# A change to a kernel

A Trainium2 kernel in raw Bass. Each change is traced through the code before it is run; then its result is given, and at the end why.

## The inputs

From the reference program:

~~~python
kernel_name = 'mk_adaln_d1_jaxref_r8_2eb056'
~~~

The reference program's inputs, by name, type and shape:

~~~text
L0_attn_x: float32 [2, 1024, 128]
L0_attn_W_dq: float32 [128, 32]
L0_attn_W_uq: float32 [32, 128]
L0_attn_W_dkv: float32 [128, 32]
L0_attn_W_uk: float32 [32, 128]
L0_attn_W_uv: float32 [32, 128]
L0_attn_W_o: float32 [128, 128]
L0_ffn_Wr1: float32 [128, 32]
L0_ffn_br1: float32 [32]
L0_ffn_Wr2: float32 [32, 8]
L0_ffn_br2: float32 [8]
L0_ffn_Ws1: float32 [128, 512]
L0_ffn_bs1: float32 [512]
L0_ffn_Ws2: float32 [512, 128]
L0_ffn_bs2: float32 [128]
L0_ffn_We1: float32 [8, 128, 512]
L0_ffn_be1: float32 [8, 512]
L0_ffn_We2: float32 [8, 512, 128]
L0_ffn_be2: float32 [8, 128]
L0_c: float32 [2, 128]
L0_wmod: float32 [128, 768]
~~~

## The kernel

This version passes the check below. Parts that the changes do not touch are left out, as marked.

~~~python
from contextlib import ExitStack
import concourse.bass as bass
from concourse import mybir
ALU = mybir.AluOpType
ACT = mybir.ActivationFunctionType
AX_X = mybir.AxisListType.X
F32 = mybir.dt.float32
BF16 = mybir.dt.bfloat16
U32 = mybir.dt.uint32
I32 = mybir.dt.int32
P = 128
LOWEST = -3.0e38
# ... lines 13 to 84 left out
def attention_order(tasks):
# ... lines 86 to 90 left out
    def turn_due():
        for x in turns:
            x[0] -= 1
        while turns and turns[0][0] <= 0:
            order.append(("turn", *turns.pop(0)[1]))
    def next_max():
        turn_due()
        if maxes:
            t, k = maxes.pop(0)
            order.append(("max", t, k))
            order.extend(BETWEEN.get((t, k), []))
            if k in LAST_MAX:
                turns.append([SPLIT, (t, LAST_MAX.index(k))])
    for _ in range(AHEAD):
        next_max()
    for g in range(tasks * NU):
        order.append(("score", g // NU, g % NU))
        if (g // NU, g % NU) in LATE:
            order.append(LATE[g // NU, g % NU])
        for _ in range(MAXES_AFTER[g] if g < len(MAXES_AFTER) else 1):
            next_max()
        while group < tasks * NG:
# ... lines 113 to 117 left out
            for k in range(group % NG, group % NG + pair):
                order.append(("weigh", group // NG, k))
                if k in LAST_GROUP:
                    outs.append((g + OUT + (group // NG == tasks - 1), (group // NG, LAST_GROUP.index(k))))
            group += pair
        while outs and outs[0][0] <= g:
            order.append(("out", *outs.pop(0)[1]))
    while group < tasks * NG:
        order.append(("weigh", group // NG, group % NG))
        if group % NG in LAST_GROUP:
            outs.append((0, (group // NG, LAST_GROUP.index(group % NG))))
# ... lines 129 to 131 left out
    for i in range(ROUTED):
        order.append(("head", i, 0))
# ... lines 134 to 137 left out
        if i + 2 < len(UPS):
            order.append(UPS[i + 2])
        if 0 <= i - FIRST_DOWN < len(DOWNS):
            order.append(DOWNS[i - FIRST_DOWN])
        if i == ROUTED - 4:
            order.append(("odds", 0, 0))
        order.append(("tail", i, 0))
    return order
def unit_banks(units, turned_out):
    last_of, held, prior = {}, [], []
    last, chain, ring = False, 0, 0
    after = units.index(turned_out)
    lent = None
    for a, (kind, t, k) in enumerate(units):
# ... lines 152 to 165 left out
        held.append(b)
        prior.append(last_of.get(b))
# ... lines 168 to 173 left out
def adaln_layer(nc, x, cT, wmod, wdqT, wdkvT, wuq, wuk, wuv, wo, wr1, br1, wr2, br2,
# ... lines 175 to 206 left out
    ROWW = C + 1
    XR = 16
    ROWS = 16
    ROUND = 1.5 * 2 ** 23
    FREE = 8
    with ExitStack() as ctx:
        def sb(name, shape, dt):
            return ctx.enter_context(nc.sbuf_tensor(name, shape, dt))
        def sem(name):
# ... lines 216 to 239 left out
        after = sb("after", [P, HQ, P], BF16)
# ... lines 241 to 263 left out
        mxp = sb("mxp", [P, 2, 2, HQ, 4], F32)
        negm = sb("negm", [P, 2, HQ * 4], F32)
        negr = sb("negr", [P, 2, HQ * 4], F32)
        neg3 = sb("neg3", [P, 2, 3, HQ * 4], BF16)
        negT = sb("negT", [3 * HQ * 4, 2, P], BF16)
        osb = sb("osb", [P, 2, 512], F32)
        r1 = osb
        rden = sb("rden", [P, 2, 4, HQ], F32)
        attn = sb("attn", [P, NT, C], F32)
        xn = attn
        raw = [attn[:, 4 * k:4 * k + 4, :].rearrange("p n c -> p (n c)") for k in (2, 3)] + [
            hT[:, HALF * k:HALF * k + HALF] for k in range(2)]
        gsgn, gabs = (raw[k].rearrange("p (k b c) -> p k b c", k=2, b=B) for k in range(2))
        ones3 = pr[0:3, NBUF - 1, 0, 0:HALF // 2].bitcast(BF16)
        aT = [hT[:, 1024:1536], hT[:, 1536:2048], hT[:, 1536:2048], osb[:, 0, :]]
        sT = [[pr[:, c, f, :] for f in range(NF)] for c in range(4)]
        weights = S3[:, 0:2, :, :].rearrange("p s a n -> p (s a n)").bitcast(F32).rearrange("p (e n) -> p e n", e=NE)
        free = parts[:, :, :, :].rearrange("p a b n -> p (a b n)")
        yk = free[:, 0:4 * NT * C].bitcast(F32).rearrange("p (n k c) -> p n k c", k=2, c=C)
        late = S3[:, 2, :, :].rearrange("p a n -> p (a n)").bitcast(F32)
        acc = late[:, 0:NT * C].rearrange("p (n c) -> p n c", c=C)
        yst = late[:, 2048:2048 + ROWS * C].rearrange("p (n c) -> p n c", c=C)
        xrow = sb("xrow", [P, XR, ROWW], F32)
        xTg = sb("xTg", [P, 2, C], F32)
        yout = attn
        junk = valt[:, :, :].rearrange("p n c -> p (n c)")[:, 0:(NE + SPARE) * ROWW].rearrange("p (r c) -> p r c", c=ROWW)
        junki = junk.bitcast(I32)
        rowsk = free[:, 0:2 * 16 * ROWW].bitcast(F32).rearrange("p (g n k c) -> p g n k c", g=2, n=4, k=2)
        rowski = free[:, 0:2 * 16 * ROWW].bitcast(I32).rearrange("p (g n k c) -> p g n k c", g=2, n=4, k=2)
        wcur = vb[:, :, :, :, :].rearrange("p a j h c -> p a (j h c)")
        hid = pr[:, 4, 0:2, :]
        scales = pr[:, 0:2, :, :].rearrange("p a h (m c) -> p (a h m) c", c=P)[:, 0:24, :].rearrange(
            "p (g n k) c -> p g n k c", g=4, n=3)
        summed = [each[:, 0:3 * P] for each in (sc[:, 2, :], mx[:, 0, :], mx[:, 1, :], mx[:, 2, :])]
        h2T = hT
        r1T = free[0:33, 8192:8192 + 2 * NT * P].bitcast(F32)
        rowm = free[:, 6400:6400 + 4 * B * C].bitcast(F32).rearrange("p (k b c) -> p k b c", k=2, b=B)
        lg = sb("lg", [P, NT, NE], F32)
        gt = sb("gt", [P, NT, NE], F32)
        pg = sb("pg", [P, NT, 2], F32)
        gsm = sb("gsm", [P, NT], F32)
        top = sb("top", [P, NT, 8], F32)
        topi = sb("topi", [P, NT, 8], U32)
        topf = sb("topf", [P, NT, 2], F32)
        tw = sb("tw", [P, NT, 2], F32)
        sel = sb("sel", [P, 4, 2, 4, NE], F32)
        chosen = sb("chosen", [P, 5 * NE], BF16)
        upper = sb("upper", [P, P], BF16)
        ones = sb("ones", [P, P], BF16)
        carry = sb("carry", [P, NE], F32)
        place = sb("place", [P, 4, NE], F32)
        place1 = sb("place1", [P, 2, 4, NE], F32)
        rowi = sb("rowi", [P, 4, 2, 4], I32)
        at_e = sb("at_e", [P, NE + 1], F32)
        upto = sb("upto", [P, NE, NE], F32)
        numt = sb("numt", [P, max(TILES)], F32)
        full_e = sb("full_e", [P, NE], F32)
        more_e = sb("more_e", [P, NE], F32)
        below = sb("below", [P, NE, NE], F32)
        ends_e = sb("ends_e", [P, NE], F32)
        gap_e = sb("gap_e", [P, NE], F32)
        took_e = sb("took_e", [P, NE], F32)
        past = sb("past", [P, max(TILES), NE], F32)
        pastw = sb("pastw", [P, max(TILES), NE], F32)
        tile_e = sb("tile_e", [P, max(TILES)], F32)
        tile_q = sb("tile_q", [P, max(TILES)], F32)
        tile_i = sb("tile_i", [P, ROUTED], I32)
        tile_r = sb("tile_r", [P, ROUTED], I32)
        rowz = sb("rowz", [P, NE], I32)
        idle = sb("idle", [P, 256], F32)
        bcur = sb("bcur", [P, FREE, NF], F32)
        turned = sb("turned", [P, 2], F32)
        sh_up = sb("sh_up", [P, FF], F32)
        sh_dn = sb("sh_dn", [P, NF, C], F32)
        NH = HQ * NQ
        kd = nc.dram_tensor("k_parts", [B, NQ, DK, 3, HQ, S], BF16, kind="Internal").ap()
        qd = nc.dram_tensor("q_parts", [B, 2, 3, NQ, DK, HQ, HALF], BF16, kind="Internal").ap()
        q0 = nc.dram_tensor("first_q_parts", [2, 3, DK, HQ, HALF], BF16, kind="Internal").ap()
        xd = nc.dram_tensor("slot_rows", [(NE * REGION + SPARE) * P, ROWW], F32, kind="Internal").ap()
        yd = nc.dram_tensor("token_results", [2 * TOK + (NE + SPARE) * P, C], F32, kind="Internal").ap()
# ... lines 344 to 350 stand in the diff
            var_ready std_ready xn_ready xT_ready hT_ready qk_ready hi_ready r1_ready mid_ready lo_ready lo1_ready
            v_ready v_done aux_ready aux_free negm_ready neg3_ready score_ready exp_done
            vb_ready pv_done o_done var2_ready
            xn2_ready gx_ready up_ready dn_ready acc_done y_ready wog_ready
            act_free rowm_ready gs_ready scale0_ready scale1_ready sum_ready""".split()
        s = {n: sem(n) for n in names}
        x_in = [s[f"x_in{k}"] for k in range(4)]
        parts_out = [s["parts_out0"], s["parts_out1"]]
# ... lines 359 to 364 stand in the diff
        QK = [(b, kq, half) for b in range(B) for half in range(2) for kq in range(2)]
        qk_bank = [bank[2], oacc[:, 0, :], oacc[:, 1, :]]
        STATS = [slice(0, 4), slice(4, 8), slice(8, 16)]
        def freed(x):
            return (s["act_free"] if x in ON_ACT else s["aux_free"], FREED[x])
        def score_bank(g):
            return bank[(WIDE + (g - WIDE) % 4) % 3 if (g - WIDE) % 4 < 3 else 3] if g >= WIDE else bank[g % RING]
        def place_of(t):
            return (t + 1) % 3, t // NQ, t % NQ
        def low_done(n):
            return (s["lo1_ready"], 1) if n == 1 else (s["lo_ready"], max(n, 1))
        def load_first_q(queue, c):
            queue.wait_ge(s[f"q_out{c}"], 48)
            queue.dma_start(S3[0:CROSS, 1, 1, QW * c:QW * c + QW],
                            q0[c].rearrange("a d h n -> (a d) (h n)").unsqueeze(1).broadcast_to([3 * DK, 3, QW])
                            ).then_inc(s[f"first_in{c}"], 16)
        def part_done(part, n):
            return low_done(n) if part == 2 else ((s["hi_ready"], s["mid_ready"])[part], n + 1)
        @block.sync
        def _(sp):
            xv = x.rearrange("b (n p) c -> p (b n) c", p=P)
            def load_x(g):
                sp.dma_start(x_sb[:, 4 * g:4 * g + 4, :], xv[:, 4 * g:4 * g + 4, :]).then_inc(x_in[g], 16)
            load_x(0)
            for dst, src in ((wd_sb[:, 0, :], wdqT), (wd_sb[:, 1, :], wdkvT), (wu_sb[:, 0, :], wuq),
                             (wu_sb[:, 1, :], wuk), (wu_sb[:, 2, :], wuv)):
                sp.dma_start(dst, src).then_inc(s["wq_in"], 16)
            for g in range(1, 4):
                load_x(g)
            sp.dma_start(wo_sb[:, :], wo).then_inc(s["wo_in"], 16)
            sp.wait_ge(s["ones_ready"], 1)
            for r3 in range(3):
                sp.dma_start(S3[CROSS:CROSS + 3, r3, 0, :].rearrange("r (m n) -> r m n", n=HALF),
                             ones3.unsqueeze(1).broadcast_to([3, HQ * S // HALF, HALF])).then_inc(s["ones_out"], 16)
            def store_first(half):
                cols = slice(HALF * half, HALF * half + HALF)
                for part in range(3):
                    for kq in range(2):
                        sp.wait_ge(*part_done(part, QK.index((0, kq, half))))
                        dst = q0[half, part] if kq else kd[0, 0, :, part, :, cols]
                        sp.dma_start(dst, parts[0:HQ * DK, kq, part, cols]).then_inc(s[("k_out", f"q_out{half}")[kq]], 16)
            def store_parts(b):
                u0 = 0 if b else 1
                for part in range(3):
                    sp.wait_ge(*part_done(part, QK.index((b, 0, 1))))
                    sp.dma_start(kd[b, u0:NQ, :, part, :, :].rearrange("u d h n -> (u d) h n"),
                                 parts[DK * HQ * u0:P, 0, part, b * S:(b + 1) * S]).then_inc(parts_out[b], 16)
                for part in range(3):
                    sp.wait_ge(*part_done(part, QK.index((b, 1, 1))))
                    for c in range(2):
                        cols = slice(b * S + HALF * c, b * S + HALF * c + HALF)
                        sp.dma_start(qd[b, c, part, u0:NQ, :, :, :].rearrange("u d h n -> (u d h) n"),
                                     parts[DK * HQ * u0:P, 1, part, cols]).then_inc(parts_out[b], 16)
            def load_k(t, cols, sem):
                r3, b, u = place_of(t)
                src = kd[b, u, :, :, :, cols].rearrange("d a h n -> (d a) h n")
                for a in range(3):
                    sp.dma_start(S3[24 * a:24 * a + 24, r3, 0, :].rearrange("r (h n) -> r h n", h=HQ)[:, :, cols],
                                 src).then_inc(sem, 16)
            def load_q(t, c, sem):
                r3, b, u = place_of(t)
                for a in range(3):
                    src = qd[b, c, a, u].rearrange("d h n -> d (h n)")
                    sp.dma_start(S3[24 * a:24 * a + 24, r3, 1, QW * c:QW * c + QW],
                                 src.unsqueeze(1).broadcast_to([DK, 3, QW])).then_inc(sem, 16)
            def load(t):
                r3, b, _ = place_of(t)
                sp.wait_ge(parts_out[b], 16 * 9)
                if t >= 3:
                    sp.wait_ge(s["score_ready"], NU * (t - 2))
                load_k(t, slice(0, S), s_in[r3])
                for c in range(2):
                    load_q(t, c, s_in[r3])
            def neg_rows(t, c):
                r3, _, _ = place_of(t)
                sp.wait_ge(*freed(("turn", t, c)))
                sp.dma_start(S3[CROSS:CROSS + 3, r3, 1, QW * c:QW * c + QW].rearrange("r (s q) -> r s q", q=P),
                             negT[:, c, :]).then_inc(s["negrow"], 16)
            for c in range(2):
                store_first(c)
                sp.wait_ge(s["k_out"], 48 * c + 48)
                load_k(0, slice(HALF * c, HALF * c + HALF), s[f"first_in{c}"])
                if c:
                    load_first_q(sp, c)
            store_parts(0)
            neg_rows(0, 0)
            load(1)
            neg_rows(0, 1)
            load(2)
            for dst, src in ((wr1_sb[:, :], wr1), (br1_sb[:, :], br1), (wr2_sb[0:32, :], wr2),
                             (wr2_sb[32:33, :], br2),
                             (be2_sb[:, :, :], be2.unsqueeze(0).broadcast_to([P, NE, C])),
                             (bs2_sb[:, :], bs2.broadcast_to([P, C])),
                             (b1_sb[:, :], b1T), (sh_up[:, :], ws1),
                             (sh_dn[:, :, :], ws2.rearrange("(f p) c -> p f c", p=P))):
                sp.dma_start(dst, src).then_inc(s["w2_in"], 16)
            for t in range(1, T):
                for c in range(2):
                    neg_rows(t, c)
                    if t == 2 and c == 0:
                        store_parts(1)
                if t + 2 < T:
                    load(t + 2)
            sp.wait_ge(s["score_ready"], NU * (T - 1))
            sp.dma_start(weights[:, :, 0:FF], we1.rearrange("e c f -> c e f")).then_inc(s["ew_in"], 16)
            for f in range(NF):
                sp.dma_start(weights[:, :, FF + C * f:FF + C * f + C],
                             we2.rearrange("e (f p) c -> f p e c", p=P)[f]).then_inc(s["ew_in"], 16)
            def load_rows(i):
                phase = max(p for p in range(3) if FIRST_TILE[p] <= i)
# ... lines 475 to 481 stand in the diff
                    sp.wait_ge(y_stored[(i - XR) % ROWS], 16 * ((i - XR) // ROWS + 1))
                at = sp.value_load(tile_r[0:1, i:i + 1], min_val=0, max_val=P * (NE * REGION + SPARE - 1))
                sp.dma_start(xrow[:, i % XR, :], xd[bass.ds(at, P), :]).then_inc(rows_in[i % XR], 16)
            sp.wait_ge(s["blank_ready"], 1)
            sp.dma_start(xd[NE * REGION * P:, :].rearrange("(d p) c -> p d c", p=P),
                         junk[:, NE:, :]).then_inc(s["filled"], 16)
            for i in range(FIRST_TILE[2]):
                load_rows(i)
            sp.wait_ge(s["rowz_ready"], 1)
            for e in range(NE):
                at = sp.value_load(rowz[0:1, e:e + 1], min_val=0, max_val=P * (NE * REGION - 1))
                sp.dma_start(xd[bass.ds(at, P), :], junk[:, e, :]).then_inc(s["filled"], 16)
            for i in range(FIRST_TILE[2], ROUTED):
                load_rows(i)
            for j in range(ROWS):
                sp.wait_ge(y_stored[j], 16 * len(range(j, ROUTED, ROWS)))
            for g in range(4):
                sp.dma_start(yk[:, 4 * g:4 * g + 4, :, :],
                             yd[0:2 * TOK, :].rearrange("(p n k) c -> p n k c", n=NT, k=2)[:, 4 * g:4 * g + 4, :, :]
                             ).then_inc(yk_in[g], 16)
            yv = out.rearrange("b (n p) c -> p (b n) c", p=P)
            for g in range(4):
                sp.wait_ge(s["y_ready"], g + 1)
                sp.dma_start(yv[:, 4 * g:4 * g + 4, :], yout[:, 4 * g:4 * g + 4, :]).then_inc(s["y_out"], 16)
            sp.wait_ge(s["y_out"], 64)
        @block.gpsimd
        def _(pool):
            link = [0]
            def chained(ins):
                link[0] += 1
                ins.then_inc(s["chain_p"], 1)
                pool.wait_ge(s["chain_p"], link[0])
            chained(pool.memset(ident[:, :], 0.0))
            chained(pool.affine_select(out=ident[:, :], in_=ident[:, :], compare_op=ALU.not_equal, fill=1.0,
                                       base=0, pattern=[[-1, P]], channel_multiplier=1))
            pool.tensor_copy(identb[:, :], ident[:, :]).then_inc(s["const_ready"], 1)
            chained(pool.memset(after[:, :, :], 0.0))
            pool.affine_select(out=after[:, :, :], in_=after[:, :, :], compare_op=ALU.is_ge, fill=LOWEST,
                               base=0, pattern=[[0, HQ], [1, P]], channel_multiplier=-1).then_inc(s["const_ready"], 1)
            chained(pool.memset(later[:, :], 0.0))
            pool.affine_select(out=later[:, HALF - P:HALF], in_=later[:, HALF - P:HALF], compare_op=ALU.is_ge,
                               fill=LOWEST, base=0, pattern=[[-1, P]], channel_multiplier=1).then_inc(s["const_ready"], 1)
            pool.memset(mxp[:, :, :, :, :], LOWEST).then_inc(s["const_ready"], 1)
            pool.iota(iota8[:, :], pattern=[[1, NE]], base=0, channel_multiplier=0,
                      allow_small_or_imprecise_dtypes=True).then_inc(s["const_ready"], 1)
            chained(pool.memset(ones3[:, :].bitcast(F32), ONES2))
            pool.sem_inc(s["ones_ready"], 1)
            pool.wait_ge(s["const_ready"], 5)
            def low(n, r):
                b, kq, half = QK[n]
                cols = slice(b * S + 512 * half, b * S + 512 * half + 512)
                pool.wait_ge(s["mid_ready"], n + 1)
                pool.tensor_tensor(parts[:, kq, 2, cols], r, parts[:, kq, 1, cols],
                                   ALU.subtract).then_inc(s["lo_ready"], 1)
                pool.wait_ge(*low_done(n))
            def residue(n):
                b, kq, half = QK[n]
                cols = slice(b * S + 512 * half, b * S + 512 * half + 512)
                pool.wait_ge(*freed(("proj", n, 0)))
                pool.wait_ge(s["hi_ready"], n + 1)
                pool.tensor_tensor(raw[n % 4], raw[n % 4], parts[:, kq, 0, cols],
                                   ALU.subtract).then_inc(s["r1b_ready"], 1)
            for n in (0, 2, 3):
                low(n, r1[:, n % 2, :])
            chained(pool.memset(vb[:, :, :, :, :], 0.0))
            chained(pool.memset(vb[:, :, :, :, DK:DK + 1], 1.0))
            chained(pool.memset(ones[:, :], 1.0))
            chained(pool.memset(chosen[:, 0:NE], 0.0))
            chained(pool.memset(upper[:, :], 1.0))
            chained(pool.affine_select(out=upper[:, :], in_=upper[:, :], compare_op=ALU.is_ge, fill=0.0,
                                       base=-1, pattern=[[1, P]], channel_multiplier=-1))
            chained(pool.memset(upto[:, :, :], 1.0))
            chained(pool.affine_select(out=upto[:, :, :], in_=upto[:, :, :], compare_op=ALU.is_ge, fill=0.0,
                                       base=0, pattern=[[1, NE], [-1, NE]], channel_multiplier=0))
            chained(pool.iota(carry[:, :], pattern=[[REGION * P, NE]], base=0, channel_multiplier=0,
                              allow_small_or_imprecise_dtypes=True))
            chained(pool.iota(at_e[:, :], pattern=[[REGION, NE + 1]], base=0, channel_multiplier=0,
                              allow_small_or_imprecise_dtypes=True))
            pool.iota(numt[:, :], pattern=[[1, max(TILES)]], base=0, channel_multiplier=0,
                      allow_small_or_imprecise_dtypes=True).then_inc(s["tile_ready"], 1)
            def junk_rows():
                chained(pool.memset(junk[:, :, :], 0.0))
                chained(pool.iota(junki[:, :, C], pattern=[[P, NE + SPARE]], base=2 * TOK, channel_multiplier=1))
                pool.sem_inc(s["blank_ready"], 1)
            def split_max(t, c):
                pool.wait_ge(s["negm_ready"], 2 * t + c + 1)
                chained(pool.tensor_copy(neg3[:, c, 0, :], negm[:, c, :]))
                chained(pool.tensor_tensor(negr[:, c, :], negm[:, c, :], neg3[:, c, 0, :], ALU.subtract))
                chained(pool.tensor_copy(neg3[:, c, 1, :], negr[:, c, :]))
                pool.tensor_tensor(neg3[:, c, 2, :], negr[:, c, :], neg3[:, c, 1, :],
                                   ALU.subtract).then_inc(s["neg3_ready"], 1)
            def values(t):
                _, b, u = place_of(t)
                if b == 0:
                    pool.wait_ge(s["v_done"], 2)
                else:
                    pool.wait_ge(*freed(("val", 3, 0)))
                if t >= 2:
                    pool.wait_ge(s["pv_done"], NG * (t - 1))
                src = valt[:, 8 * b:8 * b + 8, HQ * DK * u:HQ * DK * u + HQ * DK]
                pool.tensor_copy(vb[:, t % 2, :, :, 0:DK],
                                 src.rearrange("p j (h d) -> p j h d", h=HQ)).then_inc(s["vb_ready"], 1)
            def gate_step(step):
                if step == 0:
                    pool.wait_ge(*freed(("gates", 0, 0)))
                    chained(pool.tensor_scalar(gsgn, gabs, 0.0, 2.0, ALU.is_ge, ALU.mult))
                elif step == 1:
                    chained(pool.tensor_scalar(gsgn, gsgn, -1.0, None, ALU.add))
                elif step == 2:
                    chained(pool.tensor_tensor(gabs, gabs, gsgn, ALU.mult))
                elif step == 3:
                    chained(pool.tensor_scalar(gabs, gabs, 0.25, None, ALU.max))
                elif step == 4:
                    chained(pool.tensor_tensor(gB[:, :, :, :], gabs, gsgn, ALU.mult))
                elif step == 5:
                    pool.wait_ge(s["wo_in"], 16)
                    for b in range(B):
                        ins = pool.tensor_tensor(wog[:, b, :], wo_sb[:, :], gB[:, 0, b, :], ALU.mult)
                    ins.then_inc(s["wog_ready"], 1)
                else:
                    pool.wait_ge(s["w2_in"], 16 * 9)
                    pool.tensor_tensor(bg[:, :, :], gB[:, 1, :, :], bs2_sb[:, :].unsqueeze(1).broadcast_to([P, B, C]),
                                       ALU.mult).then_inc(s["bg_ready"], 1)
            def second_rstd(g):
                ns = slice(4 * g, 4 * g + 4)
                pool.wait_ge(s["var2_ready"], g + 1)
                chained(pool.tensor_scalar(rst[:, ns].bitcast(I32), var[:, ns].bitcast(I32), -0.5, float(0x5F3759DF),
                                           ALU.mult, ALU.add))
            def refine(g):
                ns = slice(4 * g, 4 * g + 4)
                chained(pool.tensor_tensor(nwt[:, ns], rst[:, ns], rst[:, ns], ALU.mult))
                chained(pool.tensor_tensor(nwt[:, ns], nwt[:, ns], var[:, ns], ALU.mult))
                chained(pool.tensor_scalar(nwt[:, ns], nwt[:, ns], -0.5, 1.5, ALU.mult, ALU.add))
                chained(pool.tensor_tensor(rst[:, ns], rst[:, ns], nwt[:, ns], ALU.mult))
            def second_normal(n):
                pool.tensor_scalar(xn[:, n, :], x_sb[:, n, :], mv[:, n, 0:1], rst[:, n:n + 1], ALU.subtract,
                                   ALU.mult).then_inc(s["xn2_ready"], 1)
            def scaled_rows(g):
                own = rowsk[:, g % 2, :, :, :]
                pool.wait_ge(s["rowm_ready"], 1)
                pool.wait_ge(s["xn2_ready"], 4 * g + 4)
                if g >= 2:
                    pool.wait_ge(sent[g - 2], 16 * 8)
                chained(pool.tensor_tensor(own[:, :, 0, 0:C], xn[:, 4 * g:4 * g + 4, :],
                                           rowm[:, 1, g // 2:g // 2 + 1, :].broadcast_to([P, 4, C]), ALU.mult))
                pool.iota(rowski[:, g % 2, :, :, C], pattern=[[2, 4], [1, 2]], base=8 * g, channel_multiplier=2 * NT)
            def second_rows(g):
                own = rowsk[:, g % 2, :, :, :]
                chained(pool.tensor_tensor(own[:, :, 1, 0:C], own[:, :, 0, 0:C],
                                           rowm[:, 0, g // 2:g // 2 + 1, :].broadcast_to([P, 4, C]), ALU.add))
            def first_rows(g):
                own = rowsk[:, g % 2, :, :, :]
                pool.tensor_tensor(own[:, :, 0, 0:C], own[:, :, 0, 0:C],
                                   rowm[:, 0, g // 2:g // 2 + 1, :].broadcast_to([P, 4, C]), ALU.add).then_inc(s["h2_ready"], 1)
            def hidden_rows(g):
                scaled_rows(g)
                second_rows(g)
                first_rows(g)
            def add_bias(g):
                b = g // 2
# ... lines 642 to 658 stand in the diff
            for kind, t, k in ORDER:
                if kind == "max" and k == 0 and t < 2:
                    values(t)
                elif kind == "max" and k in LAST_MAX:
                    split_max(t, LAST_MAX.index(k))
                    turned_rows += 1
                elif kind == "proj":
                    residue(t)
                    if t > 4:
                        low(t - 1, raw[(t - 1) % 4])
                elif kind == "val" and t == 2:
                    low(7, raw[3])
                elif kind == "rowmod":
                    pool.wait_ge(s["neg3_ready"], turned_rows)
                    chained(pool.memset(r1T[32:33, :], 1.0))
                    pool.sem_inc(s["pad_ready"], 1)
                elif kind == "gates":
                    gates = list(range(7))
                elif kind == "wo" and t < 2:
                    norms.append((t, -12 * t))
                elif kind == "x2t" and t >= 2 and k == t - 2:
                    hidden_rows(t)
                    if t == 2:
                        add_bias(t)
                elif kind == "score":
                    if k == VALUES_AT and 2 <= t + 1 < T:
                        values(t + 1)
                    if t == T - 1 and k == 2:
                        junk_rows()
                    if gates:
                        gate_step(gates.pop(0))
                    for g, step in norms:
                        if step == NORM_AT:
                            second_rstd(g)
                        elif NORM_AT < step <= NORM_AT + 3:
                            refine(g)
                        elif NORM_AT + 3 < step <= NORM_AT + 7:
                            second_normal(4 * g + step - NORM_AT - 4)
                        elif step == NORM_AT + 9:
                            scaled_rows(g)
                        elif step == NORM_AT + 11:
                            second_rows(g)
                        elif step == NORM_AT + 13:
                            first_rows(g)
                        elif step == NORM_AT + 15:
                            add_bias(g)
                    norms = [(g, step + 1) for g, step in norms if step < NORM_AT + 15]
                    at = NU * t + k
                    if sends and sends[0][0] <= at:
                        pool.wait_ge(s["score_ready"], at)
                        send(*sends.pop(0)[1])
                elif kind == "pf" and t < 2:
                    first = max([at + SEND_LAG] + [x[0] + SEND_EVERY for x in sends])
                    sends += [(first + SEND_EVERY * m, (t, m // 2, m % 2)) for m in range(8)]
                elif kind == "pf" and t == 2:
                    sends += [(0, (t, m // 2, m % 2)) for m in range(8)]
                elif kind == "pf":
                    for m in range(8):
                        send(t, m // 2, m % 2)
                    add_bias(t)
                elif kind == "tail":
                    for _ in range(min(2, len(sends))):
                        send(*sends.pop(0)[1])
                    scatter(t)
        @block.scalar
        def _(act):
            act.dma_start(cT_sb[:, :], cT).then_inc(s["c_in"], 16)
            act.dma_start(wmod_sb[:, 0:2 * C], wmod[:, 0:2 * C]).then_inc(s["wm_in0"], 16)
            act.dma_start(wmod_sb[:, 2 * C:], wmod[:, 2 * C:]).then_inc(s["wm_in1"], 16)
            act.wait_ge(s["c_in"], 16)
            act.activation(cs[:, :], cT_sb[:, :], ACT.Silu).then_inc(s["cs_ready"], 1)
            def root(k):
                ns = STATS[k]
                act.wait_ge(s["var_ready"], k + 1)
                act.activation(std[:, ns], var[:, ns], ACT.Sqrt).then_inc(s["std_ready"], 1)
            def h_out(g):
                act.wait_ge(s["xT_ready"], g + 1)
                if g == 0:
                    act.wait_ge(s["mod_done"], 1)
                act.activation(hT[:, 512 * g:512 * g + 512], bank[g % 2], ACT.Identity,
# ... lines 739 to 849 left out
            for kind, t, k in ORDER:
                if kind == "score":
                    exps(t, k)
                    if weighed and weighed[0][0] <= NU * t + k:
                        o_out(*weighed.pop(0)[1])
# ... lines 855 to 864 left out
                elif kind == "weigh" and k in LAST_GROUP:
                    weighed.append((at + 1, (t, LAST_GROUP.index(k))))
                elif kind == "out" and weighed and weighed[0][1] == (t, k):
                    o_out(*weighed.pop(0)[1])
# ... lines 869 to 880 left out
                elif kind == "begin":
                    o_out(*weighed.pop(0)[1])
# ... lines 883 to 911 left out
        def _(dve):
# ... lines 913 to 1111 left out
            def slots_of(g, a):
                if g == 0:
                    dve.wait_ge(s["tile_ready"], 1)
# ... lines 1115 to 1123 left out
                dve.scalar_tensor_tensor(out=rowi[:, g], in0=rows, scalar=0.0, in1=rows, op0=ALU.mult,
                                         op1=ALU.add).then_inc(s["rowi_ready"], 1)
                dve.wait_ge(s["rowi_ready"], g + 1)
                if g == 3:
                    dve.tensor_copy(rowz[:, :], carry[:, :]).then_inc(s["rowz_ready"], 1)
            def tile_list(p, part):
# ... lines 1130 to 1142 left out
                elif part == 2:
# ... lines 1144 to 1148 left out
                    dve.tensor_scalar(tile_r[:, at:at + n], tile_q[:, 0:n], float(P), None,
                                      ALU.mult).then_inc(s["list_ready"], 1)
# ... lines 1151 to 1158 left out
            def shared_out(c, a):
# ... lines 1160 to 1165 left out
                dve.wait_ge(s["x3_ready"], c + 1)
# ... lines 1167 to 1184 left out
            def y_out(i):
                dve.wait_ge(s["dn_ready"], i + 1)
                if i >= ROWS:
                    dve.wait_ge(y_stored[i % ROWS], 16 * (i // ROWS))
                dve.tensor_tensor(yst[:, i % ROWS:i % ROWS + 1, :], oacc[:, i % 2:i % 2 + 1, 0:P],
# ... lines 1190 to 1197 left out
            for kind, t, k in ORDER:
# ... lines 1199 to 1227 left out
                elif kind == "wo":
                    second_x(t, k, a)
                    if t < 2:
                        norms.append((t, 0))
# ... lines 1232 to 1245 left out
                elif kind == "lg":
                    logits_out(t, k, a)
                    if t < 2:
                        bests.append((t, 0))
# ... lines 1250 to 1267 left out
                elif kind == "begin":
                    experts.append(expert(0))
# ... lines 1270 to 1272 left out
                elif kind == "first":
                    experts.append(expert(1))
# ... lines 1275 to 1278 left out
                elif kind == "head":
                    if t + 2 < ROUTED:
                        experts.append(expert(t + 2))
# ... lines 1282 to 1662 left out
def kernel(**inputs):
# ... lines 1664 to 1681 left out
    for name, v in data.items():
        v = _np.ascontiguousarray(v)
        arrays[f"in_{name}"] = v
        args.append(nc.dram_tensor(f"in_{name}", v.shape, _mybir.dt.from_np(v.dtype), kind="ExternalInput").ap())
# ... lines 1686 to 1689 left out
~~~

## The check

Each version is built for the chip and then run in the instruction-level simulator with its race detector on. The run must end, and the outputs must be finite and agree with the reference within bounds. A version can fail by a data race, a semaphore race, a deadlock, NaN or inf, wrong values, a read of memory that it has not written, or a refusal by the build. The simulator fills memory that was never written with NaN and refuses most reads of bytes that still belong to an earlier tile.

## Change 1, to the kernel above

~~~diff
--- before.py
+++ after.py
@@ -344,7 +344,7 @@
         names = """x_in0 x_in1 x_in2 x_in3 c_in wm_in0 wm_in1 wq_in wo_in w2_in k_out q_out0 q_out1 parts_out0 parts_out1 ones_out first_in0 first_in1 s_in0 s_in1 s_in2 negrow y_out ew_in
             rows_in0 rows_in1 rows_in2 rows_in3 rows_in4 rows_in5 rows_in6 rows_in7 rows_in8 rows_in9 rows_in10 rows_in11 rows_in12 rows_in13 rows_in14 rows_in15
             y_stored0 y_stored1 y_stored2 y_stored3 y_stored4 y_stored5 y_stored6 y_stored7 y_stored8 y_stored9 y_stored10 y_stored11 y_stored12 y_stored13 y_stored14 y_stored15 y0_ready
-            blank_ready filled rowz_ready x3_ready sent0 sent1 sent2 sent3 rowi_ready list_ready tile_ready
+            blank_ready filled rowz_ready x3_ready sent0 sent1 sent2 sent3 odd_sent2 odd_sent3 rowi_ready list_ready tile_ready
             shift_ready yk_in0 yk_in1 yk_in2 yk_in3 bg_ready chosen_ready rowmod_ready h2_ready
             xt_ready xt_done up_w down_w hid_ready y_done
             const_ready pad_ready chain_v chain_p chain_a cs_ready csb_ready comp_ready wqkv_ready mod_ready mod_done r1b_ready ones_ready
@@ -359,6 +359,7 @@
         s_in = [s[f"s_in{k}"] for k in range(3)]
         rows_in = [s[f"rows_in{k}"] for k in range(XR)]
         sent = [s[f"sent{k}"] for k in range(4)]
+        sent_by = {g: (sent[g], s[f"odd_sent{g}"]) for g in (2, 3)}
         y_stored = [s[f"y_stored{k}"] for k in range(ROWS)]
         yk_in = [s[f"yk_in{k}"] for k in range(4)]
         block = ctx.enter_context(nc.Block())
@@ -475,7 +476,8 @@
                 if i == FIRST_TILE[phase]:
                     sp.wait_ge(s["list_ready"], phase + 1)
                     for g in range((0, 2, 3)[phase], phase + 2):
-                        sp.wait_ge(sent[g], 16 * 8)
+                        for sem, sends in [(sent[g], 8)] if g < 2 else [(each, 4) for each in sent_by[g]]:
+                            sp.wait_ge(sem, 16 * sends)
                     if phase == 2:
                         sp.wait_ge(s["filled"], 16 * (NE + 1))
                 if i >= XR:
@@ -642,17 +644,25 @@
                 tiles = slice(4 * g, 4 * g + 4)
                 pool.tensor_tensor(x_sb[:, tiles, :], x_sb[:, tiles, :],
                                    bg[:, b:b + 1, :].broadcast_to([P, 4, C]), ALU.add).then_inc(s["x3_ready"], 1)
+            def two_ago_landed(sem, count):
+                if len(flying) == 2:
+                    pool.wait_ge(*flying.pop(0))
+                flying.append((sem, count))
             def send(g, n, k):
+                if g >= 2:
+                    two_ago_landed(sent_by[g][k], 16 * (n + 1))
                 if n == 0 and k == 0:
                     pool.wait_ge(s["rowi_ready"], g + 1)
                     pool.wait_ge(s["h2_ready"], g + 1)
                 pool.indirect_dma_start(xd, bass.IndirectOffsetOnAxis(ap=rowi[:, g, k, n:n + 1], axis=0),
-                                        rowsk[:, g % 2, n, k, :], None).then_inc(sent[g], 16)
+                                        rowsk[:, g % 2, n, k, :], None).then_inc(sent[g] if g < 2 else sent_by[g][k], 16)
             def scatter(i):
                 pool.wait_ge(s["y_done"], i + 1)
+                two_ago_landed(y_stored[i % ROWS], 16 * (i // ROWS + 1))
                 pool.indirect_dma_start(yd, bass.IndirectOffsetOnAxis(ap=xrow[:, i % XR, C:C + 1].bitcast(I32), axis=0),
                                         yst[:, i % ROWS, :], None).then_inc(y_stored[i % ROWS], 16)
             sends = []
+            flying = []
             norms = []
             gates = []
             turned_rows = 0
~~~

### Trace

1. The diff, hunk by hunk.
 - `names`: adds `odd_sent2` and `odd_sent3`, two semaphores.
 - After `sent`: adds `sent_by = {g: (sent[g], s[f"odd_sent{g}"]) for g in (2, 3)}`.
 - `load_rows` on SP: the wait per group becomes one of 16*8 for g < 2, or two waits of 16*4 for g of 2 and 3.
 - Pool: adds `two_ago_landed(sem, count)`. `send` calls it for g >= 2 and picks its increment semaphore by k. `scatter` calls it with `y_stored[i % ROWS]`. `flying = []` is new.
 - No buffer, bank, shape or access pattern changes.

2. Names and semaphore budget. `s = {n: sem(n) for n in names}` runs over the split string, so both new names exist before `sent_by` reads them. The printed list comes to about 134 names, against the 256 on the core, of which some are reserved. In `load_rows`, `for sem, sends in ...` rebinds `sem` and `sends` only as locals of that function. `load_rows` never calls the outer `sem(name)`, and the `sends` list of the pool belongs to another function. `flying` is bound before the loop over `ORDER` that first calls `send`. Nothing is undefined.

3. Who increments what. The sends of one group come as `(t, m // 2, m % 2)` for m in 0..7, so (n,k) runs (0,0), (0,1), (1,0), (1,1), up to (3,0), (3,1). For g = 0 and 1 all eight add 16 to `sent[g]`, reaching 128. For g = 2, k = 0 gives `sent[2]` four increments (64) and k = 1 gives `odd_sent2` four (64). Group 3 does the same with its own pair.

4. Do all waits on these semaphores still match? In `load_rows`, `range((0, 2, 3)[phase], phase + 2)` is 0,1 for phase 0, 2 for phase 1 and 3 for phase 2. Phase 0 waits `sent[0]` and `sent[1]` for 128, which is reached. Phase 1 waits `sent[2]` and `odd_sent2` for 64 each. Phase 2 waits the group 3 pair for 64 each. Exactly four sends stand behind each 64, so no send is missed and no wait is out of reach. The other printed wait is in `scaled_rows`: `pool.wait_ge(sent[g - 2], 16 * 8)` under `if g >= 2`. There g - 2 is 0 or 1, the groups that keep a single semaphore, so 128 is still reached. No other printed line waits on `sent`; the left-out lines cannot be checked.

5. Can an intermediate wait be met by the wrong increments? The Trainium skill on DMA warns that two DMAs in flight sharing one semaphore can satisfy an earlier DMA's count before it lands, since engines finish independently. So the new waits of 16*(n+1) need at most one DMA in flight per semaphore. Group 2 by hand, with `flying` empty:
 - (0,0): no wait; append (`sent[2]`, 16); issue.
 - (0,1): length 1, no wait; append (`odd_sent2`, 16); issue.
 - (1,0): length 2, waits `sent[2]` >= 16. Only one DMA on that semaphore has been issued, so 16 means it has landed. Append (`sent[2]`, 32); issue.
 - (1,1): waits `odd_sent2` >= 16, likewise exact.
 - (3,1): waits `odd_sent2` >= 48 from (2,1); three DMAs have been issued there, all counted.
 Each wait precedes the next increment of its semaphore on the same queue, so no ambiguity arises.

6. Does interleaving with scatters break that? In `tail`, up to two sends are followed by `scatter(t)`. The list is a FIFO of at most two, shared by both kinds. When any entry is added, everything at least two entries older has been waited for. Two sends with equal (g,k) have a send of the other k between them, so they stand at least two apart, and extra scatters only widen that. If group 3 is sent directly under `pf` while group 2 entries remain queued, it uses a different pair and the same FIFO. Two scatters on one `y_stored[j]` stand 16 scatters apart. The condition holds in every mix.

7. Scatter counts. Scatter i appends 16*(i // 16 + 1): i = 0 gives 16, i = 15 gives 16 on `y_stored[15]`, i = 16 gives 32 on `y_stored[0]`. That equals the number of scatters on that semaphore including i, times 16. A middle trip: scatter 18 directly after 16 and 17 waits `y_stored[0]` >= 32, and scatter 32, the next on that semaphore, is not issued yet. The last two entries are never popped by the pool, but SP waits every `y_stored[j]` for `16 * len(range(j, ROUTED, ROWS))` before loading `yk`. The waits of DVE and SP on these semaphores keep their counts.

8. Can the new pool waits close a cycle? A popped entry always names a DMA issued earlier on the pool queue, with its own `rowi_ready`, `h2_ready` or `y_done` wait already passed. `flying.append` precedes those waits within a call, but that entry is popped only by a later call, after the DMA was issued. A DMA itself waits on no semaphore, by the Trainium skill, so landing depends on no engine blocked behind the pool. The order in which sends and scatters are issued is unchanged; SP and DVE see at most a delay.

9. Were any orderings removed? `send` keeps `rowi_ready` and `h2_ready` at (0,0), and the pool queue carries them to the later sends. The reuse of `rowsk` slot 0 by group 2 still follows `sent[0]`, and slot 1 by group 3 follows `sent[1]`. SP's later load of `yk` into `free`, over those rows, follows both semaphores of groups 2 and 3 through the phase waits. `xd` reads in phases 1 and 2 follow all eight sends of the new group. The source rows and offsets of each indirect DMA are untouched, so values do not move.

10. Weighing. The riskiest new access is the intermediate wait on a semaphore that several DMAs feed. The split by k in `sent_by[g][k]`, together with `if len(flying) == 2: pool.wait_ge(*flying.pop(0))`, keeps one DMA in flight per semaphore. The next risk, a stale 128, is closed by the 4-send counts in `load_rows` and by `scaled_rows` reaching only groups 0 and 1. The remaining doubt is an unprinted wait on `sent[2]` or `sent[3]`. The forecast is that the version passes.

Verdict before the run: it passes the check (chance of passing: 92 in 100).

### Result

The version passed the check. It also gave the right result on a Trainium2 chip.

## Why change 1 passed

A near version failed with a semaphore race:

~~~text
SemaphoreRace: Pool (I-1401) waits for semaphore $163 sent2 >= 16, which can be met by Pool (I-1393) (incremented it to 16) and also by Pool (I-1397) (incremented it to 32): on hardware the wait may pass after either.
~~~

From that version to this one:

~~~diff
--- before.py
+++ after.py
@@ -345,5 +345,5 @@
             rows_in0 rows_in1 rows_in2 rows_in3 rows_in4 rows_in5 rows_in6 rows_in7 rows_in8 rows_in9 rows_in10 rows_in11 rows_in12 rows_in13 rows_in14 rows_in15
             y_stored0 y_stored1 y_stored2 y_stored3 y_stored4 y_stored5 y_stored6 y_stored7 y_stored8 y_stored9 y_stored10 y_stored11 y_stored12 y_stored13 y_stored14 y_stored15 y0_ready
-            blank_ready filled rowz_ready x3_ready sent0 sent1 sent2 sent3 rowi_ready list_ready tile_ready
+            blank_ready filled rowz_ready x3_ready sent0 sent1 sent2 sent3 odd_sent2 odd_sent3 rowi_ready list_ready tile_ready
             shift_ready yk_in0 yk_in1 yk_in2 yk_in3 bg_ready chosen_ready rowmod_ready h2_ready
             xt_ready xt_done up_w down_w hid_ready y_done
@@ -360,4 +360,5 @@
         rows_in = [s[f"rows_in{k}"] for k in range(XR)]
         sent = [s[f"sent{k}"] for k in range(4)]
+        sent_by = {g: (sent[g], s[f"odd_sent{g}"]) for g in (2, 3)}
         y_stored = [s[f"y_stored{k}"] for k in range(ROWS)]
         yk_in = [s[f"yk_in{k}"] for k in range(4)]
@@ -476,5 +477,6 @@
                     sp.wait_ge(s["list_ready"], phase + 1)
                     for g in range((0, 2, 3)[phase], phase + 2):
-                        sp.wait_ge(sent[g], 16 * 8)
+                        for sem, sends in [(sent[g], 8)] if g < 2 else [(each, 4) for each in sent_by[g]]:
+                            sp.wait_ge(sem, 16 * sends)
                     if phase == 2:
                         sp.wait_ge(s["filled"], 16 * (NE + 1))
@@ -649,10 +651,10 @@
             def send(g, n, k):
                 if g >= 2:
-                    two_ago_landed(sent[g], 16 * (2 * n + k + 1))
+                    two_ago_landed(sent_by[g][k], 16 * (n + 1))
                 if n == 0 and k == 0:
                     pool.wait_ge(s["rowi_ready"], g + 1)
                     pool.wait_ge(s["h2_ready"], g + 1)
                 pool.indirect_dma_start(xd, bass.IndirectOffsetOnAxis(ap=rowi[:, g, k, n:n + 1], axis=0),
-                                        rowsk[:, g % 2, n, k, :], None).then_inc(sent[g], 16)
+                                        rowsk[:, g % 2, n, k, :], None).then_inc(sent[g] if g < 2 else sent_by[g][k], 16)
             def scatter(i):
                 pool.wait_ge(s["y_done"], i + 1)
~~~

The place most easily broken is the new wait on a DMA still counted together with a later one. `two_ago_landed` keeps up to two DMAs in flight and waits for the older. If both add to one semaphore, the older one's count can be filled by increments of the newer.

The near version did that: every send of group 2 added to `sent[2]`, and the wait was `16 * (2 * n + k + 1)`. Its message names the case: the wait `sent2 >= 16` by I-1401 can be met by I-1393 (to 16) or by I-1397 (to 32), both issued before the wait.

In this version `.then_inc(sent[g] if g < 2 else sent_by[g][k], 16)` puts alternate sends on different semaphores, and `two_ago_landed(sent_by[g][k], 16 * (n + 1))` counts each alone. When the pool waits for `sent[2]` >= 16, in the call of `send` for (1,0) or in a `scatter` before it, only (0,0) has been issued on it.

SP's total is split to match: four sends on each semaphore, `16 * sends` = 64.

The rule comes from the message and from the Trainium skill on DMA: a semaphore shared by two DMAs in flight whose increments are not ordered does not tell, below their full count, which has landed. The chip run gave the right result.

The trace in hindsight. The forecast was right. Step 5 decided it, with step 6 for sends mixed with scatters and step 4 for the split 64s. A clause of step 8 is false: it says that `flying.append` precedes the `rowi_ready`, `h2_ready` and `y_done` waits within a call, but `scatter` waits for `y_done` before it calls `two_ago_landed`; the step's conclusion stands, since an entry is popped only by a later call. Step 5's walk leaves scatters out: in `tail` a `scatter` follows up to two sends, so the scatter may be the call that pops (0,0); step 6 covers that case. Step 2's 134 is the exact count of the printed names; step 4's doubt about waits on `sent` in left-out lines is settled by the pass.

To carry over. When a wait is added for one DMA of a stream while a later one is in flight, check that each increment of the same semaphore that the wait does not count is ordered after the wait or after the increments that it counts, and that every wait for the stream's total is split to match.
